# A change to a kernel

A Trainium2 kernel in raw Bass. Each change is traced through the code before it is run; then its result is given, and at the end why.

## The inputs

The reference program's inputs, by name, type and shape:

~~~text
x: float32 [2, 512, 1024]
ctx_4096: float32 [2, 1024, 1024]
L0_attn_Wqkv: float32 [1024, 768]
L0_attn_bqkv: float32 [768]
L0_attn_Wo: float32 [256, 1024]
L0_attn_bo: float32 [1024]
L0_xattn_x1_scale: float32 [1]
L0_xattn_x1_zp: float32 [1]
L0_xattn_x2_scale: float32 [1]
L0_xattn_x2_zp: float32 [1]
L0_ffn_c1_w: float32 [16, 1024]
L0_ffn_c2_w: float32 [3584, 16]
L0_ffn_w1: float32 [3584, 1024]
L0_ffn_w2t: float32 [3584, 1024]
~~~

## The kernel

This version passes the check below. Parts that the changes do not touch are left out, as marked.

~~~python
from contextlib import ExitStack
import concourse.bass as bass
from concourse import mybir
P = 128
F32 = mybir.dt.float32
F32R = mybir.dt.float32r
BF16 = mybir.dt.bfloat16
ALU = mybir.AluOpType
ACT = mybir.ActivationFunctionType
AX = mybir.AxisListType
KB = 1024
BANK = 512
U1_BANK = 4
# ... lines 14 to 20 stand in the diff
def job_order():
    both = lambda kind, a: [(kind, a, 0), (kind, a, 1)]
    jobs = both("T1", 0) + both("T1", 1) + both("T1", 2) + [("V", 0, 0)] + both("T1", 3)
    jobs += [("V", 0, 1), ("Q", 0, 0), ("R", 0), ("Q", 0, 1), ("R", 1), ("Q", 0, 2), ("Q", 0, 3), ("V", 1, 0)]
# ... lines 25 to 41 left out
PLAIN = 2
FIRST_ORDER = [(0, 0), (1, 0), (0, 1), (1, 1)]
PLAIN_ORDER = [(0, 1), (1, 1), (0, 0), (1, 0)]
FAST_ORDER = [(0, 0), (1, 1), (0, 1), (1, 0)]
C_BANK = {(0, 0): 4, (0, 1): 2, (1, 1): 1, (1, 0): 0}
FIRST_C_BANK = {(0, 0): 5, (1, 0): 0, (0, 1): 2, (1, 1): 1}
# ... lines 48 to 53 stand in the diff
def nth(*job):
    return JOBS.index(job)
def last_in(b):
# ... lines 57 to 59 left out
def nth_chain(rnd, t):
    return next(n for n, (r, first, count) in enumerate(CHAINS) if r == rnd and first <= t < first + count)
def decoder_layer(nc, x_in, xT_in, ctx_in, wqkv, bqk, bv, wo, bo, s1, z1, s2, z2, c1, c2, w1, w2, out):
    D = x_in.shape[2]
    NT = x_in.shape[0]
    NB = 2
    TB = NT // NB
    KD = D // P
    HD = wqkv.shape[3]
    DC = HD // P
    RANK = c1.shape[2]
    SLOTS = P // RANK
    BLK = 64
    NG = c2.shape[0]
    GH = c2.shape[2]
    GJ = GH // P
    SB = TB * P
    SCALE = 1.0 / 16.0
    assert (D, NT, HD, GH, SB, HD ** 0.5) == (1024, 8, 256, BANK // 2, BANK, 1 / SCALE)
    base = (nc.sbuf_base + 31) // 32 * 32
    def at(name, kb, shape, dt):
        t = nc.alloc_sbuf_tensor_at(name, shape, dt, offset=base + int(kb * KB))
        size = 2 if dt == BF16 else 4
        for d in shape[1:]:
            size *= d
        assert base + int(kb * KB) + size <= nc.sbuf_usable_end, name
        return t
    x = at("x", 0, [P, NT, D], F32)
    xT_hi = [at(f"xT_hi{b}", 32 + 32 * b, [P, KD, SB], F32R) for b in range(NB)]
    xT_lo = [at(f"xT_lo{b}", 48 + 32 * b, [P, KD, SB], F32R) for b in range(NB)]
    xT_raw = at("xT_raw", 80, [P, KD, SB], F32)
# ... lines 91 to 117 left out
    H = KD // 2
    T_hi = {n: at(f"T{n}_hi", 96 + 16 * i, [P, H, SB], F32R) for i, n in enumerate((1, 2, 4))}
    T_lo = {n: at(f"T{n}_lo", 104 + 16 * i, [P, H, SB], F32R) for i, n in enumerate((1, 2, 4))}
    h_hi = at("h_hi", 144, [P, GJ, NT * P], F32R)
    h_lo = at("h_lo", 152, [P, GJ, NT * P], F32R)
    w2_hi = at("w2_hi", 160, [P, GJ, D], F32R)
    w2_lo = at("w2_lo", 168, [P, GJ, D], F32R)
    lo_r11, lo_r12, lo_r21, lo_r22, cut_tmp, lo_A11, lo_S1, slot0, slot1, slot2 = (
        at(n, 176 + 2 * i, [P, H, P], F32R) for i, n in enumerate((
            "lo_r11", "lo_r12", "lo_r21", "lo_r22", "cut_tmp", "lo_A11", "lo_S1", "slot0", "slot1", "slot2")))
    r11, r12, r21, r22, tmp = (at(n, 176 + 2 * i, [P, H, P], F32) for i, n in enumerate((
        "r11", "r12", "r21", "r22", "tmp")))
    raws = (r11, r12, r21, r22)
    T_raw = {n: at(f"T{n}_raw", 104 + 16 * i, [P, H, SB], F32) for i, n in enumerate((1, 2, 4))}
    T_raw[3] = at("T3_raw", 80, [P, H, SB], F32)
    T3_part = at("T3_part", 64, [P, H, SB], F32)
# ... lines 134 to 139 stand in the diff
    bo_b = at("bo_b", 200, [P, D], F32)
    bv_b = at("bv_b", 204, [P, HD], F32)
    smalls = [206.0]
    def small(name, shape, dt):
        t = at(name, smalls[0], shape, dt)
        size = 2 if dt == BF16 else 4
        for d in shape[1:]:
            size *= d
        smalls[0] += (size + 31) // 32 * 32 / KB
# ... lines 149 to 155 stand in the diff
    order = small("order", [P, BLK], BF16)
    stats = small("stats", [P, NT, 12], F32)
    sdev = small("sdev", [P, NT], F32)
    mv = small("mv", [P, NT, 2], F32)
    rstd = small("rstd", [P, NT], F32)
    nmr = small("nmr", [P, NT], F32)
# ... lines 162 to 164 left out
    smax = small("smax", [P, NT], F32)
    nbias = small("nbias", [P, NT], F32)
    qmul = small("qmul", [P, NT], F32)
    qadd = small("qadd", [P, NT], F32)
    psum_row = small("psum_row", [P, NT], F32)
    q1_sum = small("q1_sum", [P, NT], F32)
# ... lines 171 to 176 left out
    with ExitStack() as ctx:
        banks = ctx.enter_context(nc.psum_tensor("bank", [P, 8 * BANK], F32))
        bank = [banks[:, i * BANK:(i + 1) * BANK] for i in range(8)]
# ... lines 180 to 184 left out
        q1T_bank = bank[7][:, :].bitcast(BF16)
        def sem(name):
            return ctx.enter_context(nc.semaphore(name))
        x_loaded = [sem(f"x_loaded{t}") for t in range(NT)]
# ... lines 189 to 196 left out
        r_loaded = [sem(f"r_loaded{i}") for i in range(4)]
        w2_loaded = [sem(f"w2_loaded{j}") for j in range(2)]
        stored = sem("stored")
# ... lines 200 to 205 stand in the diff
        hi_done = sem("hi_done")
        bank_free = sem("bank_free")
        vec = sem("vec")
# ... lines 209 to 234 left out
        q1T_done = sem("q1T_done")
# ... lines 236 to 249 left out
        comb_done = sem("comb_done")
        w2_hi_done = sem("w2_hi_done")
        w2_lo_done = sem("w2_lo_done")
# ... lines 253 to 259 stand in the diff
        pick_ready = sem("pick_ready")
        prod_done = sem("prod_done")
        p1_copied = sem("p1_copied")
        sum_done = sem("sum_done")
        hid_done = sem("hid_done")
# ... lines 265 to 268 left out
        def job_bank(*job):
            return bank[nth(*job) % RING]
# ... lines 271 to 274 left out
        def token_pair(p, h):
            return (slice(None), slice(4 * h, 4 * h + 4), slice(2 * p * P, 2 * (p + 1) * P))
        def on_act(rnd, t):
            return rnd == 2 or rnd == 1 and t < TB
        def nth_var(rnd, t):
            return t if rnd == 1 else TB + t
        def value_halves(b, i):
            first, second = (bank[7], job_bank("V", b, i)) if (b, i) == (0, 0) else 2 * (job_bank("V", b, i),)
            return first[:, 0:HD], second[:, HD:2 * HD]
        NU = 2 * NT
        PAIRS = NT // 2
        def cuts_before(g):
            if isinstance(g, int) and g < PLAIN:
                return 4 * g
            return (g - PLAIN) * 7 + 4 * PLAIN
        def fast(g, per, n):
            return (g - PLAIN) * per + (n + 1)
        def summed(g, name):
            return fast(g, len(SUMS), SUMS.index(name))
        def c_order(g):
            if isinstance(g, int) and g < PLAIN:
                return PLAIN_ORDER if g else FIRST_ORDER
            return FAST_ORDER
        def tile_order(g):
            first = isinstance(g, int) and g == 0
            return list(range(NT)) if first else list(range(TB, NT)) + list(range(TB))
        def c_bank(g, r, b):
            first = isinstance(g, int) and g == 0
            return (FIRST_C_BANK if first else C_BANK)[r, b]
        def pair_order(g):
            swapped = isinstance(g, int) and 0 < g < PLAIN
            return (2, 3, 0, 1) if swapped else (0, 1, 2, 3)
        def unit_banks(g):
            return FIRST_BANKS if isinstance(g, int) and g == 0 else UNIT_BANKS
        def last_unit_on(g, b):
            return max(p for p in range(NU) if unit_banks(g)[p] == b)
        def xT_block(a, b):
            return xT_hi[b][:, H * a:H * a + H, :], xT_lo[b][:, H * a:H * a + H, :]
        B11, B12, B21, B22 = xT_block(0, 0), xT_block(0, 1), xT_block(1, 0), xT_block(1, 1)
# ... lines 314 to 320 stand in the diff
            def load_x(*tiles):
                for t in tiles:
                    sp.dma_start(x[:, t, :], x_in[t]).then_inc(x_loaded[t], 16)
            def load_W(i, *halves):
                for h in halves:
                    k = slice(h * KD // 2, (h + 1) * KD // 2)
                    sp.dma_start(W_raw[:, i, k, :], wqkv[i][:, k, :]).then_inc(W_loaded[i][h], 16)
# ... lines 328 to 331 left out
            for dst, src in ((bqk_s[:, :], bqk), (bv_b[:, :], bv.partition_broadcast(P)),
                             (bo_b[:, :], bo.partition_broadcast(P))):
                sp.dma_start(dst, src).then_inc(bias_loaded, 16)
# ... lines 335 to 337 left out
            sp.dma_start(xT_raw[:, :, :], xT_in).then_inc(xT_loaded, 16)
            for i, src in enumerate((s1, z1, s2, z2)):
                sp.dma_start(qp[:, i:i + 1], src.partition_broadcast(P)).then_inc(qp_loaded, 16)
            sp.wait_ge(mm_done, nth("Q", 0, 3) + 1)
            for i in range(NB * KD):
                if i >= 4:
                    sp.wait_ge(q2_done, i - 3)
                sp.dma_start(ctx_slot[i % 4], ctx_in[i]).then_inc(ctx_loaded[i % 4], 16)
            def load_r(g, i):
                r, a = divmod(i, 2)
                sp.dma_start(raws[i][:, :, :].rearrange("p k m -> p (k m)"),
                             w1[g * GJ + r][:, a * BANK:(a + 1) * BANK]).then_inc(r_loaded[i], 16)
            def load_w2(g, j):
                sp.dma_start(w2_raw[:, j, :], w2[g * GJ + j]).then_inc(w2_loaded[j], 16)
            def load_c2(g):
                for i in range(SLOTS):
                    sp.dma_start(c2_raw[RANK * i:RANK * (i + 1), :], c2[g]).then_inc(c2_loaded, 16)
            sp.wait_ge(mm_done, nth("V", 1, 1) + 1)
            sp.dma_start(c1_raw[:, :, :], c1).then_inc(c1_loaded, 16)
            sp.wait_ge(mm_done, nth("O", 1, 1) + 1)
            for i in range(4):
                load_r(0, i)
            for j in range(GJ):
                load_w2(0, j)
            sp.wait_ge(mm_done, nth("CB", 1, 1) + 1)
# ... lines 363 to 379 stand in the diff
                t = tile_order(NG - 1)[p // 2]
                sp.wait_ge(unit_added, (NG - 1) * NU + p + 1)
                sp.dma_start(out[t], x[:, t, :]).then_inc(stored, 16)
            t = tile_order(NG - 1)[NT - 1]
            for n in range(2):
                c = slice(n * BANK, (n + 1) * BANK)
                sp.wait_ge(unit_added, (NG - 1) * NU + NU - 1 + n)
                sp.dma_start(out[t][:, c], x[:, t, c]).then_inc(stored, 16)
            sp.wait_ge(stored, 16 * (NT + 1))
        @block.gpsimd
        def _(pool):
            nc.gpsimd.memset(id_f[:, :], 0.0).then_inc(ident_zeroed, 1)
            pool.wait_ge(ident_zeroed, 1)
            nc.gpsimd.affine_select(out=id_f[:, :], in_=id_f[:, :], compare_op=ALU.not_equal, fill=1.0,
                                    base=0, pattern=[[-1, P]], channel_multiplier=1).then_inc(ident_ready, 1)
            for n, i in enumerate(W_ORDER):
                for h in range(2):
# ... lines 397 to 401 left out
                    nc.gpsimd.tensor_tensor(W_lo[:, i, k, :], W_raw[:, i, k, :], W_hi[:, i, k, :].bitcast(F32),
                                            ALU.subtract).then_inc(W_lo_done, 1)
            pool.wait_ge(bias_loaded, 48)
            def add_bo(*tiles):
                for t in tiles:
# ... lines 407 to 410 left out
                    nc.gpsimd.tensor_tensor(x[:, t, :], x[:, t, :], bo_b[:, :], ALU.add).then_inc(bo_added, 1)
            def lo_xT(p):
                for h in range(2):
                    pool.wait_ge(xT_hi_done, 2 * p + h + 1)
                    at_pair = token_pair(p, h)
                    nc.gpsimd.tensor_tensor(xT_lo[1][at_pair], xT_raw[at_pair], xT_hi[1][at_pair].bitcast(F32),
                                            ALU.subtract).then_inc(xT_lo_done, 1)
# ... lines 418 to 422 left out
            def add_q2(b, i):
                if i == 1:
                    if b == 0:
                        pool.wait_ge(bo_added, NT)
# ... lines 427 to 431 left out
                add = q2_sum[b][:, :].bitcast(F32) if i > 1 else q2[b][:, 0, :]
                nc.gpsimd.tensor_tensor(q2_sum[b][:, :], add, q2[b][:, i, :],
                                        ALU.add).then_inc(q2_summed if i == KD - 1 else summing, 1)
            def cut_Wo():
                pool.wait_ge(Wo_hi_done, 1)
                nc.gpsimd.tensor_tensor(Wo_lo[:, :, :], Wo_raw[:, :, :], Wo_hi[:, :, :].bitcast(F32),
                                        ALU.subtract).then_inc(Wo_lo_done, 1)
            def convert_ctx(*tiles):
                for i in tiles:
# ... lines 441 to 443 left out
                    nc.gpsimd.tensor_scalar(q2[i // KD][:, i % KD, :], ctx_slot[i % 4], -(ROUND + CENTRE), 1.0,
                                            ALU.add, ALU.mult).then_inc(q2_done, 1)
# ... lines 446 to 463 left out
            nc.gpsimd.tensor_tensor(odd, c1_wide.to_broadcast([P, KD, SLOTS // 2, RANK]), odd.bitcast(F32),
                                    ALU.subtract).then_inc(c1_done, 1)
            for i in range(1, KD):
                add_q2(1, i)
            def add_corr(t):
                pool.wait_ge(normed, TB + t + 1)
                pool.wait_ge(bank_free, nth("CB", t // TB, 1) + 1)
                nc.gpsimd.tensor_tensor(x[:, t, :], x[:, t, :], corr[:, t // TB, :], ALU.add).then_inc(corr_added, 1)
            def norm3(t):
# ... lines 473 to 475 left out
                nc.gpsimd.tensor_scalar(xn3[t % 4][:, :], x[:, t, :], rstd[:, t:t + 1], nmr[:, t:t + 1], ALU.mult,
                                        ALU.add).then_inc(normed3, 1)
            def lo_A(g, i, raw, hi, lo):
                pool.wait_ge(A_hi_done, cuts_before(g) + (i + 1))
                nc.gpsimd.tensor_tensor(lo[:, :, :], raw[:, :, :], hi[:, :, :].bitcast(F32), ALU.subtract).then_inc(A_lo_done, 1)
            def lo_w2(g, j):
                pool.wait_ge(w2_hi_done, g * GJ + (j + 1))
                nc.gpsimd.tensor_tensor(w2_lo[:, j, :], w2_raw[:, j, :], w2_hi[:, j, :].bitcast(F32), ALU.subtract).then_inc(w2_lo_done, 1)
# ... lines 484 to 486 left out
            def T_step(dst, a, b, op, half):
                k = slice(2 * half, 2 * half + 2)
                a, b = (v[:, k, :].bitcast(F32) for v in (a, b))
                nc.gpsimd.tensor_tensor(dst[:, k, :], a, b, op).then_inc(T_summing, 1)
# ... lines 491 to 496 left out
            def sum_T2(half):
                T_step(T_raw[2], B22[0], T_raw[1], ALU.subtract, half)
                T_step(T_raw[2], T_raw[2], B22[1], ALU.add, half)
            def sum_T4(half):
                T_step(T_raw[4], B21[0], T_raw[2], ALU.subtract, half)
                T_step(T_raw[4], T_raw[4], B21[1], ALU.add, half)
            def sum_T3(half):
                T_step(T3_part, B22[0], B12[0], ALU.subtract, half)
                T_step(T3_part, T3_part, B22[1], ALU.add, half)
                T_step(T_raw[3], T3_part, B12[1], ALU.subtract, half)
            def lo_T(n, half):
                pool.wait_ge(T_hi_done, 2 * (1, 2, 4, 3).index(n) + half + 1)
                k = slice(2 * half, 2 * half + 2)
                nc.gpsimd.tensor_tensor(T_lo[n][:, k, :], T_raw[n][:, k, :], T_hi[n][:, k, :].bitcast(F32),
                                        ALU.subtract).then_inc(T_lo_done, 1)
            plain_lo(0, 0)
# ... lines 513 to 519 stand in the diff
                plain_lo(0, i)
            for t in range(6, NT):
                norm3(t)
            lo_w2(0, 0)
            lo_w2(0, 1)
            pool.wait_ge(bank_free, NJ)
            pool.wait_ge(mm_done, nth("XA", NT - 1, 1) + 1)
# ... lines 527 to 537 left out
            lo_w2(1, 0)
            lo_w2(1, 1)
            lo_T(2, 0)
            lo_T(2, 1)
            pool.wait_ge(hid_done, 4 * (PLAIN - 1) + 2)
# ... lines 543 to 545 left out
            lo_T(4, 1)
            lo_T(3, 0)
            lo_T(3, 1)
# ... lines 549 to 554 stand in the diff
                combine(g, 0, tmp, r21, r22, ALU.add)
                lo_A(g, 0, r11, slot0, lo_A11)
                lo_A(g, 1, tmp, slot1, lo_S1)
                combine(g, 1, tmp, tmp, r11, ALU.subtract)
                combine(g, 2, r21, r11, r21, ALU.subtract)
                pool.wait_ge(r_loaded[1], g * 16 + 16)
# ... lines 561 to 571 stand in the diff
                n = nth_chain(rnd, t)
                s = slice(t, t + CHAINS[n][2])
                if on_act(rnd, t):
                    act.wait_ge(var_done, nth_var(rnd, s.stop - 1) + 1)
                else:
                    act.wait_ge(mv_done, s.stop if rnd == 0 else NT + s.stop - TB)
# ... lines 578 to 586 left out
            def norm(rnd, t):
# ... lines 588 to 594 left out
                dst = xn[:, t % 2, :]
                mul, add = (qmul, qadd) if rnd == 1 else (rstd, nmr)
# ... lines 597 to 617 left out
            def hi_Q(b, c):
# ... lines 619 to 621 left out
                dst = (q_hi if c < DC else k_hi)[b]
                nc.scalar.activation(dst[:, c % DC, :], job_bank("Q", b, c)[:, :], ACT.Identity,
                                     bias=bqk_s[:, c:c + 1], scale=1.0).then_inc(hi_done, 1)
            def hi_V(b, i):
# ... lines 626 to 628 left out
                if (b, i) == (0, 0):
                    for s, pv in enumerate(value_halves(0, 0)):
                        last = nc.scalar.activation(v_hi[0][:, s, :], pv, ACT.Copy)
                    last.then_inc(hi_done, 1)
# ... lines 633 to 657 left out
            def copy_q1T(t):
                act.wait_ge(q1T_done, t + 1)
# ... lines 660 to 663 left out
            def centre_q1(t):
# ... lines 665 to 669 left out
                if t >= 4:
                    act.wait_ge(q1T_done, t - 3)
# ... lines 672 to 675 left out
            def plain_hi(g, i):
                if i == 0:
                    if g == 0:
                        act.wait_ge(mm_done, nth("O", 1, 1) + 1)
                    else:
                        act.wait_ge(hid_done, 4 * g)
                act.wait_ge(r_loaded[i], 16 * g + 16)
                hi_A(g, i, raws[i], (slot0, slot1, slot2, cut_tmp)[i])
            def hi_w2(g, j):
                act.wait_ge(w2_loaded[j], g * 16 + 16)
                if isinstance(g, int) and g == 0:
                    act.wait_ge(mm_done, nth("XA", NT - 1, 1) + 1)
                nc.scalar.activation(w2_hi[:, j, :], w2_raw[:, j, :], ACT.Copy).then_inc(w2_hi_done, 1)
            def hi_T_sum(n, half):
                act.wait_ge(T_summing, {1: 3, 2: 8, 4: 12, 3: 17}[n] + {1: 3, 2: 2, 4: 2, 3: 3}[n] * half)
# ... lines 691 to 697 stand in the diff
                    act.wait_ge(mm_done, nth("U", 0) + 1)
                else:
                    act.wait_ge(u1_done, 1)
                nc.scalar.activation(u_stack[:, b * SB:(b + 1) * SB], u_bank[b][:, :], ACT.Copy).then_inc(u_hi_done, 1)
            def hi_h(g, r, b):
                if isinstance(g, int) and g < PLAIN:
                    act.wait_ge(hid_done, 4 * g + c_order(g).index((r, b)) + 1)
                else:
                    act.wait_ge(sum_done, summed(g, f"c{r + 1}{b + 1}"))
                nc.scalar.activation(h_hi[:, r, b * SB:(b + 1) * SB], bank[c_bank(g, r, b)][:, :],
                                     ACT.Relu).then_inc(h_hi_done, 1)
            def both(f, *a):
                f(*a, 0)
                f(*a, 1)
            act.wait_ge(eps_ready, 1)
# ... lines 713 to 838 left out
            act.wait_ge(score_done, PAIRS)
# ... lines 840 to 847 left out
            hi_w2(1, 0)
            hi_w2(1, 1)
# ... lines 850 to 852 left out
            with act.Fori(PLAIN, NG) as g:
                act.wait_ge(hid_done, g * 4)
                act.wait_ge(r_loaded[0], g * 16 + 16)
                hi_A(g, 0, r11, slot0)
                act.wait_ge(comb_done, fast(g, 4, 0))
                hi_A(g, 1, tmp, slot1)
                act.wait_ge(comb_done, fast(g, 4, 1))
                hi_A(g, 2, tmp, slot2)
# ... lines 861 to 874 stand in the diff
                for c in FAST_ORDER[1:]:
                    hi_h(g, *c)
        @block.vector
        def _(dve):
# ... lines 879 to 892 left out
            def mean_of(rnd, kind, t):
                dve.wait_ge(bank_free, nth(kind, t, 1) + 1)
                nc.vector.tensor_scalar(mean32[rnd][:, t:t + 1], row_sum[rnd][:, t:t + 1], -1.0 / (32 * D), None,
                                        ALU.mult).then_inc(mean_ready, 1)
            def norm_scale(rnd, t):
# ... lines 898 to 907 left out
                if rnd == 1:
                    nc.vector.tensor_scalar(qmul[:, s], rstd_ps[:, s], inv1, None, ALU.mult)
                    link(nc.vector.scalar_tensor_tensor(nmr_ps[:, s], mean, minus, rstd_ps[:, s], ALU.mult, ALU.mult))
                    nc.vector.tensor_scalar(qadd[:, s], nmr_ps[:, s], inv1, qp[:, 1:2], ALU.mult,
                                            ALU.add).then_inc(rstd_ready, 1)
                else:
                    nc.vector.reciprocal(rstd[:, s], root[:, s])
                    nc.vector.scalar_tensor_tensor(nmr[:, s], mean, minus, rstd_ps[:, s], ALU.mult,
                                                   ALU.mult).then_inc(rstd_ready, 1)
# ... lines 917 to 924 left out
            def norm_xT(p):
# ... lines 926 to 929 left out
                for h in range(2):
                    part = xT_raw[token_pair(p, h)]
                    link(nc.vector.tensor_tensor(part, part, scale, ALU.mult))
                    last = nc.vector.tensor_tensor(part, part, shift, ALU.add)
                    if h == 0:
                        last.then_inc(xT_normed, 1)
# ... lines 936 to 942 left out
            def lo_V(b, i):
                dve.wait_ge(mm_done, nth("V", b, i) + 1)
                if (b, i) == (0, 0):
                    for pv in value_halves(0, 0):
                        last = nc.vector.tensor_tensor(pv, pv, bv_b[:, :], ALU.add)
                    last.then_inc(vbias_added, 1)
                    dve.wait_ge(hi_done, nth_hi("V", 0, 0) + 1)
                    for s, pv in enumerate(value_halves(0, 0)):
                        last = nc.vector.tensor_tensor(v_lo[0][:, s, :], pv, v_hi[0][:, s, :].bitcast(F32), ALU.subtract)
# ... lines 952 to 954 left out
                nc.vector.tensor_tensor(
                    pv, pv, bv_b[:, :].rearrange("p (o d) -> p o d", o=1).to_broadcast([P, 2, HD]),
                    ALU.add).then_inc(vbias_added, 1)
# ... lines 958 to 960 left out
            def maxima(b):
                for i in range(TB):
# ... lines 963 to 965 left out
                    nc.vector.tensor_scalar(nbias[:, n:n + 1], smax[:, n:n + 1], -SCALE, None,
                                            ALU.mult).then_inc(nbias_ready, 1)
# ... lines 968 to 982 left out
            def add_WO(t):
                dve.wait_ge(bo_added, t + 1)
                dve.wait_ge(mm_done, nth("WO", t, 1) + 1)
                if on_act(1, t):
                    nc.vector.scalar_tensor_tensor(x[:, t, :], job_pair("WO", t), pinv[:, t:t + 1], x[:, t, :], ALU.mult,
                                                   ALU.add, accum_out=row_sum[1][:, t:t + 1]).then_inc(bank_free, 2)
                    mean_of(1, "WO", t)
                else:
                    nc.vector.scalar_tensor_tensor(x[:, t, :], job_pair("WO", t), pinv[:, t:t + 1], x[:, t, :], ALU.mult,
                                                   ALU.add).then_inc(bank_free, 2)
            def round_ctx(i):
                r = ctx_slot[i % 4]
                dve.wait_ge(ctx_scaled, i + 1)
                nc.vector.tensor_scalar(r, r, QMAX, ROUND, ALU.min, ALU.add).then_inc(ctx_rounded, 1)
            def round_q1(t):
                r = xn[:, t % 2, :]
                dve.wait_ge(normed, TB + t + 1)
                nc.vector.tensor_scalar(r, r, QMAX, ROUND, ALU.min, ALU.add).then_inc(q1_rounded, 1)
# ... lines 1001 to 1005 left out
            def row_biases():
                dve.wait_ge(q1_done, NT)
                nc.vector.tensor_scalar(rowbias[:, :], q1_sum[:, :], rb_mul, rb_add, ALU.mult,
                                        ALU.add).then_inc(rowbias_ready, 1)
# ... lines 1010 to 1025 left out
            def cut_c2(g, off=0):
                dve.wait_ge(c2_loaded, g * (16 * SLOTS) + 16 * SLOTS)
                half = slice(P // 2, P)
                link(nc.vector.tensor_copy(c2_stack[:, :], c2_raw[:, :]), off)
                nc.vector.tensor_tensor(c2_stack[half, :], c2_raw[half, :], c2_stack[half, :].bitcast(F32),
                                        ALU.subtract).then_inc(c2_done, 1)
            def late_c2():
                half = slice(P // 2, P)
                dve.wait_ge(c2_hi_done, 1)
                nc.vector.tensor_tensor(c2_stack[half, :], c2_raw[half, :], c2_stack[half, :].bitcast(F32),
                                        ALU.subtract).then_inc(c2_done, 1)
# ... lines 1037 to 1043 stand in the diff
                first = cmax[:, :].rearrange("p (b o) -> p b o", o=1).to_broadcast(wide)
                dve.wait_ge(score_done, g * PAIRS + (n + 1))
                link(nc.vector.tensor_reduce(bmax[:, :], sc, AX.X, ALU.max), off)
# ... lines 1047 to 1053 stand in the diff
                nc.vector.scalar_tensor_tensor(h_lo[:, r, s], bank[c_bank(g, r, b)][:, :], 0.0,
                                               h_hi[:, r, s].bitcast(F32), ALU.max, ALU.subtract).then_inc(h_lo_done, 1)
            def add_sum(dst, src, part):
# ... lines 1057 to 1085 stand in the diff
                c = slice(n * BANK, (n + 1) * BANK)
                dve.wait_ge(unit_done, g * NU + (p + 1))
                if isinstance(g, int) and g == 0:
                    if p == 0:
                        dve.wait_ge(rowbias_ready, 1)
                        dve.wait_ge(normed3, NT)
                    nc.vector.scalar_tensor_tensor(x[:, t, c], bank[unit_banks(g)[p]][:, :], rowbias[:, t:t + 1],
                                                   x[:, t, c], ALU.add, ALU.add).then_inc(unit_added, 1)
                else:
                    nc.vector.tensor_tensor(x[:, t, c], bank[unit_banks(g)[p]][:, :], x[:, t, c],
                                            ALU.add).then_inc(unit_added, 1)
# ... lines 1097 to 1134 left out
            nc.vector.scalar_tensor_tensor(rb_add, rb_mul, float(D), d1, ALU.mult, ALU.mult).then_inc(qp_ready, 1)
# ... lines 1136 to 1147 left out
            nc.vector.tensor_copy(id_b[:, :], id_f[:, :]).then_inc(id_b_ready, 1)
# ... lines 1149 to 1158 left out
            nc.vector.tensor_scalar(ones_r[:, :], id_f[:, :], 0.0, 1.0, ALU.mult, ALU.add).then_inc(ones_r_ready, 1)
# ... lines 1160 to 1210 left out
            cut_c2(0)
            row_biases()
            dve.wait_ge(order_ready, 1)
# ... lines 1214 to 1221 stand in the diff
            lo_h(0, 1, 0)
            pick_first(0, 2)
            pick_first(0, 3)
            dve.wait_ge(score_done, PAIRS)
# ... lines 1226 to 1251 left out
            for g in range(1, PLAIN):
                unit_sums(g - 1)
                dve.wait_ge(score_done, g * PAIRS + PAIRS)
# ... lines 1255 to 1261 left out
            with dve.Fori(PLAIN, NG - 1) as g:
                off = (g - PLAIN) * links
                dve.wait_ge(score_done, g * PAIRS + PAIRS)
# ... lines 1265 to 1273 left out
        def _(pe):
# ... lines 1275 to 1280 left out
            def split_mm(dst, pairs, between=lambda n: None, open_ended=False):
                for n, ((ah, al), (bh, bl)) in enumerate(pairs):
# ... lines 1283 to 1285 left out
                    last = nc.tensor.matmul(dst, al, bh, start=False, stop=n == len(pairs) - 1 and not open_ended)
                return last
            def transpose_norm(rnd, t):
# ... lines 1289 to 1292 left out
                for h in range(2):
                    job = ("T1" if rnd == 0 else "T3", t, h)
                    take_bank(*job)
                    for k in range(4):
                        c = slice((4 * h + k) * P, (4 * h + k + 1) * P)
                        src = xn3[t % 4][:, c] if rnd == 2 else xn[:, t % 2, c]
                        last = nc.tensor.transpose(job_bank(*job)[:, k * P:(k + 1) * P], src, id_f[:, :])
                    last.then_inc(mm_done, 1)
            def spread_rows(p):
                pe.wait_ge(rstd_ready, nth_chain(0, TB) + 1)
                take_bank("R", p)
                for s, rows in enumerate((rstd, nmr)):
                    for i in range(2):
                        t, c = TB + 2 * p + i, (2 * s + i) * P
                        last = nc.tensor.transpose(job_bank("R", p)[:, c:c + P],
                                                   rows[:, t:t + 1].to_broadcast([P, P]), id_f[:, :])
                last.then_inc(mm_done, 1)
            def first_values(between):
# ... lines 1311 to 1327 left out
                for s in range(2):
                    made("T1", s, 1)
                    for k in range(KD):
                        last = nc.tensor.matmul(out[s], xT_lo[0][:, k, cols[s]], W_hi[:, 2, k, :], start=False,
# ... lines 1332 to 1343 left out
            def project_v(b, i, halfway=lambda: None):
# ... lines 1345 to 1348 left out
                for s in range(2):
# ... lines 1350 to 1355 left out
                    last = split_mm(job_bank("V", b, i)[:, s * HD:(s + 1) * HD],
# ... lines 1357 to 1367 left out
            def transpose_probs(b, i):
                take_bank("PT", b, i)
                pe.wait_ge(exp_done, b * TB + i + 1)
                for k in range(TB):
                    last = nc.tensor.transpose(job_bank("PT", b, i)[:, k * P:(k + 1) * P],
# ... lines 1373 to 1401 left out
            def transpose_q1(t):
# ... lines 1403 to 1405 left out
                for k in range(KD):
                    last = nc.tensor.transpose(q1T_bank[:, k * P:(k + 1) * P], q1[:, t % 4, k * P:(k + 1) * P],
                                               id_b[:, :])
                last.then_inc(q1T_done, 1)
            def quantised_product(t):
# ... lines 1411 to 1415 left out
                for n in range(2):
                    take_bank("XA", t, n)
                    for k in range(KD):
                        last = nc.tensor.matmul(job_bank("XA", t, n)[:, :], q1T[:, t % 2, k, :],
                                                q2[t // TB][:, k, n * BANK:(n + 1) * BANK],
                                                start=k == 0, stop=k == KD - 1)
                    last.then_inc(mm_done, 1)
            def rank_projection(b):
# ... lines 1424 to 1429 left out
                for part in (xT_hi, xT_lo):
# ... lines 1431 to 1434 left out
                    for k in range(KD):
                        last = nc.tensor.matmul(u_bank[b][:, :], c1_cut[:, k].rearrange("p s r -> p (s r)"),
                                                part[b][:, k, :], start=k == 0 and part is xT_hi,
                                                stop=k == KD - 1 and part is xT_lo)
                last.then_inc(u1_done if b else mm_done, 1)
            def score_pair(g, n):
                if n == 0:
                    pe.wait_ge(c2_done, g + 1)
                if isinstance(g, int) and g == 0:
# ... lines 1444 to 1448 left out
                    if n >= 2:
                        pe.wait_ge(pick_ready, n - 1)
                else:
                    pe.wait_ge(pick_ready, g * PAIRS + (n - 1))
                for s in range(2):
                    t = 2 * pair_order(g)[n] + s
                    last = nc.tensor.matmul(score_bank[n % 2][:, s * GH:(s + 1) * GH], u_stack[:, t * P:(t + 1) * P],
                                            c2_stack[:, :], start=True, stop=True)
                last.then_inc(score_done, 1)
            def product(dst, hi, lo, B, first, closed=False, between=lambda n: None):
                B_hi, B_lo = B
                for k in range(H):
                    between(k)
                    nc.tensor.matmul(dst, hi[:, k, :], B_hi[:, k, :], start=first and k == 0, stop=False)
# ... lines 1463 to 1479 stand in the diff
                else:
                    before = g - 1
                    pe.wait_ge(unit_added, before * NU + (last_unit_on(before, b) + 1))
            def plain_hidden(g, r, b, between=lambda n: None, opened=False):
                dst = bank[c_bank(g, r, b)][:, :]
                if not opened:
                    hidden_bank(g, c_bank(g, r, b))
                for a in range(2):
                    i = 2 * r + a
                    pe.wait_ge(A_lo_done, cuts_before(g) + i + 1)
                    last = product(dst, (slot0, slot1, slot2, cut_tmp)[i], (lo_A11, lo_r12, lo_r21, lo_r22)[i], xT_block(a, b),
                                   a == 0 and not opened, a == 1 and opened, lambda k: between(H * a + k))
                if opened:
                    last.then_inc(hid_done, 1)
            def fast_hidden(g):
# ... lines 1495 to 1498 left out
                product(bank[0][:, :], slot0, lo_A11, B11, True, True).then_inc(prod_done, 1)
# ... lines 1500 to 1502 left out
                product(bank[2][:, :], slot1, lo_S1, (T_hi[1], T_lo[1]), True, True).then_inc(prod_done, 1)
                hidden_bank(g, 1)
                cut_ready(2)
                pe.wait_ge(T_lo_done, 4)
# ... lines 1507 to 1527 stand in the diff
                if b in banks[:p]:
                    before = max(q for q in range(p) if banks[q] == b)
                    pe.wait_ge(unit_added, g * NU + (before + 1))
                elif b in [c_bank(g, *c) for c in c_order(g)]:
                    pe.wait_ge(h_lo_done, g * 4 + ([c_bank(g, *c) for c in c_order(g)].index(b) + 1))
                elif b == 3 and not (isinstance(g, int) and g < PLAIN):
                    pe.wait_ge(sum_done, summed(g, "v22"))
# ... lines 1535 to 1538 left out
            def outputs(g, last_group=False):
                for p in range(NU):
# ... lines 1541 to 1546 left out
                    dst = bank[unit_banks(g)[p]][:, :]
                    for j in range(GJ):
                        if p == 0:
                            pe.wait_ge(w2_lo_done, g * GJ + (j + 1))
                        nc.tensor.matmul(dst, h_hi[:, j, m], w2_hi[:, j, c], start=j == 0, stop=False)
                        nc.tensor.matmul(dst, h_hi[:, j, m], w2_lo[:, j, c], start=False, stop=False)
                        last = nc.tensor.matmul(dst, h_lo[:, j, m], w2_hi[:, j, c], start=False, stop=j == GJ - 1)
                    last.then_inc(unit_done, 1)
# ... lines 1555 to 1619 left out
            score_pair(0, 0)
            score_pair(0, 1)
            transpose_norm(2, 6)
# ... lines 1623 to 1629 stand in the diff
            hidden_mask(0, 0, 1)
            hidden_mask(0, 1, 1)
            for g in range(1, PLAIN):
# ... lines 1633 to 1635 left out
                hidden_mask(g, *PLAIN_ORDER[0])
                hidden_mask(g, *PLAIN_ORDER[1])
                pe.wait_ge(pick_ready, g * PAIRS + PAIRS)
                for c in PLAIN_ORDER[2:]:
                    hidden_bank(g, c_bank(g, *c))
                    opening_mask(g, *c)
# ... lines 1642 to 1649 left out
def kernel(x, ctx_4096, L0_attn_Wqkv, L0_attn_bqkv, L0_attn_Wo, L0_attn_bo, L0_xattn_x1_scale, L0_xattn_x1_zp,
# ... lines 1651 to 1656 left out
    B, S, D = x.shape
    HD = D // 4
# ... lines 1659 to 1684 left out
~~~

## The check

Each version is built for the chip and then run in the instruction-level simulator with its race detector on. The run must end, and the outputs must be finite and agree with the reference within bounds. A version can fail by a data race, a semaphore race, a deadlock, NaN or inf, wrong values, a read of memory that it has not written, or a refusal by the build. The simulator fills memory that was never written with NaN and refuses most reads of bytes that still belong to an earlier tile.

## Change 1, to the kernel above

~~~diff
--- before.py
+++ after.py
@@ -14,7 +14,7 @@
 RING = 6
 EPS = 1e-5
 WARM = 44
-FLOOR = -2.0 ** 120
+PICK_STEP = 2.0 ** 120
 ROUND = 12582912.0
 QMAX = 255.0
 CENTRE = 128.0
@@ -48,6 +48,7 @@
 FIRST_BANKS = [3, 4, 5, 0, 2, 1, 3, 4, 5, 0, 2, 1, 3, 4, 5, 0]
 UNIT_BANKS = [5, 3, 4, 1, 2, 0, 5, 3, 4, 1, 2, 0, 5, 3, 4, 1]
 SUMS = ("u2", "u4", "c11", "u7", "v22", "c22", "c12", "c21")
+PRODS, MASKED = 3, 3
 CHAINS = [(0, 0, 1), (0, 1, 1), (0, 2, 2), (0, 4, 4), (1, 0, 2), (1, 2, 2), (1, 4, 2), (1, 6, 2), (2, 0, 2), (2, 2, 2), (2, 4, 2), (2, 6, 2)]
 W_ORDER = (2, 0, 1)
 HI_KINDS = ("T1", "Q", "V", "PT", "O", "T3")
@@ -134,6 +135,8 @@
     w2_raw = at("w2_raw", 168, [P, GJ, D], F32)
     sums = at("sums", 144, [P, 2, GJ, NT * P], F32)
     pick = at("pick", 196, [P, NT, GH], BF16)
+    pick_pair = at("pick_pair", 196, [P, 2, 2, GH], BF16)
+    mask_T = [at("mask_T0", 198, [P, TB, GJ, P], BF16), at("mask_T1", 150, [P, TB, GJ, P], BF16)]
     u_stack = at("u_stack", 200, [P, NT * P], F32R)
     c2_raw = at("c2_raw", 204, [P, GH], F32)
     c2_stack = at("c2_stack", 205, [P, GH], F32R)
@@ -149,7 +152,6 @@
         return t
     id_f = small("id_f", [P, P], F32)
     id_b = small("id_b", [P, P], BF16)
-    floor_b = id_b
     bqk_s = small("bqk_s", [P, 2 * DC], F32)
     consts = small("consts", [P, 3], F32)
     eps, eps_root, uncentre = (consts[:, i:i + 1] for i in range(3))
@@ -200,6 +202,7 @@
         ident_zeroed = sem("ident_zeroed")
         ident_ready = sem("ident_ready")
         id_b_ready = sem("id_b_ready")
+        order_counted = sem("order_counted")
         order_ready = sem("order_ready")
         qp_ready = sem("qp_ready")
         mm_done = sem("mm_done")
@@ -253,7 +256,8 @@
         T_summing = sem("T_summing")
         T_hi_done = sem("T_hi_done")
         T_lo_done = sem("T_lo_done")
-        floor_ready = sem("floor_ready")
+        mask_loaded = [sem(f"mask_loaded{b}") for b in range(NB)]
+        masked = sem("masked")
         c2_done = sem("c2_done")
         c2_hi_done = sem("c2_hi_done")
         score_done = sem("score_done")
@@ -314,7 +318,11 @@
         T_hi[3], T_lo[3] = B12
         u7, u4 = sums[:, 0, 1, 0:SB], sums[:, 1, 1, 0:SB]
         u2, p1 = sums[:, 0, 0, SB:], sums[:, 1, 0, SB:]
-        v22 = sums[:, 1, 1, SB:]
+        u4_masked = p1
+        def mask_of(r, b):
+            return mask_T[b][:, :, r, :]
+        def by_tile(part):
+            return part.rearrange("p (t m) -> p t m", t=TB)
         block = ctx.enter_context(nc.Block())
         @block.sync
         def _(sp):
@@ -363,17 +371,33 @@
             load_c2(0)
             sp.wait_ge(c2_done, 1)
             load_c2(1)
-            def next_group(g, last):
+            def turn_mask(g, n):
+                sp.wait_ge(pick_ready, g * PAIRS + (n + 1))
+                sp.wait_ge(hid_done, 4 * PLAIN)
+                half = slice(2 * (n % 2), 2 * (n % 2) + 2)
+                sp.dma_start_transpose(mask_T[n // 2][:, half, :, :].rearrange("p t r m -> p (t r) m"),
+                                       pick_pair[:, n % 2, :, :].rearrange("p t h -> p (t h)")
+                                       ).then_inc(mask_loaded[n // 2], 16)
+            def next_group(g, last, masks=True):
                 sp.wait_ge(hid_done, g * 4 + 4)
                 for i in (2, 3, 0, 1):
                     load_r(g + 1, i)
                 if not last:
                     sp.wait_ge(c2_done, g + 2)
                     load_c2(g + 2)
+                if masks:
+                    sp.wait_ge(masked, fast(g + 1, MASKED, -1))
+                    turn_mask(g + 1, 0)
+                    turn_mask(g + 1, 1)
                 sp.wait_ge(unit_done, g * NU + NU)
                 for j in range(GJ):
                     load_w2(g + 1, j)
-            with sp.Fori(0, NG - 2) as g:
+                if masks:
+                    turn_mask(g + 1, 2)
+                    turn_mask(g + 1, 3)
+            for g in range(PLAIN - 1):
+                next_group(g, False, masks=False)
+            with sp.Fori(PLAIN - 1, NG - 2) as g:
                 next_group(g, False)
             next_group(NG - 2, True)
             for p in range(1, NU - 2, 2):
@@ -513,7 +537,9 @@
             for t in range(NT):
                 add_corr(t)
             nc.gpsimd.iota(order[:, :], pattern=[[-1, BLK]], base=BLK, channel_multiplier=0,
-                           allow_small_or_imprecise_dtypes=True).then_inc(order_ready, 1)
+                           allow_small_or_imprecise_dtypes=True).then_inc(order_counted, 1)
+            pool.wait_ge(order_counted, 1)
+            nc.gpsimd.tensor_scalar(order[:, :], order[:, :], PICK_STEP, 0.0, ALU.mult, ALU.add).then_inc(order_ready, 1)
             for t in range(6):
                 norm3(t)
             for i in range(1, 4):
@@ -549,6 +575,9 @@
             def combine(g, n, dst, a, b, op):
                 nc.gpsimd.tensor_tensor(dst[:, :, :], a[:, :, :], b[:, :, :], op).then_inc(comb_done, 1)
                 pool.wait_ge(comb_done, fast(g, 4, n))
+            def add_mask(g, dst, part, r, b):
+                pool.wait_ge(mask_loaded[b], (g - PLAIN) * 32 + 32)
+                nc.gpsimd.tensor_tensor(by_tile(dst), by_tile(part), mask_of(r, b), ALU.add).then_inc(masked, 1)
             with pool.Fori(PLAIN, NG) as g:
                 pool.wait_ge(r_loaded[2], g * 16 + 16)
                 pool.wait_ge(r_loaded[3], g * 16 + 16)
@@ -561,11 +590,17 @@
                 combine(g, 3, r11, r12, tmp, ALU.subtract)
                 lo_A(g, 2, tmp, slot2, cut_tmp)
                 lo_A(g, 3, r12, slot0, lo_r12)
+                lo_w2(g, 0)
                 lo_A(g, 4, r21, slot1, lo_r21)
-                lo_w2(g, 0)
+                pool.wait_ge(sum_done, summed(g, "u2"))
+                add_mask(g, p1, p1, 0, 0)
                 lo_A(g, 5, r11, slot2, lo_r11)
+                pool.wait_ge(sum_done, summed(g, "c11"))
+                add_mask(g, u4_masked, u4, 0, 1)
+                lo_A(g, 6, r22, slot0, lo_r22)
+                pool.wait_ge(sum_done, summed(g, "u7"))
+                add_mask(g, u7, u7, 1, 0)
                 lo_w2(g, 1)
-                lo_A(g, 6, r22, slot0, lo_r22)
         @block.scalar
         def _(act):
             def roots(rnd, t):
@@ -691,7 +726,7 @@
                 k = slice(2 * half, 2 * half + 2)
                 nc.scalar.activation(T_hi[n][:, k, :], T_raw[n][:, k, :], ACT.Copy).then_inc(T_hi_done, 1)
             def copy_p1(g):
-                act.wait_ge(prod_done, fast(g, 4, 0))
+                act.wait_ge(prod_done, fast(g, PRODS, 0))
                 nc.scalar.activation(p1, bank[0][:, :], ACT.Copy).then_inc(p1_copied, 1)
             def hi_u(b):
                 if b == 0:
@@ -861,14 +896,14 @@
                 copy_p1(g)
                 act.wait_ge(r_loaded[1], g * 16 + 16)
                 hi_A(g, 3, r12, slot0)
-                act.wait_ge(prod_done, fast(g, 4, 1))
+                hi_w2(g, 0)
+                act.wait_ge(prod_done, fast(g, PRODS, 1))
                 act.wait_ge(comb_done, fast(g, 4, 2))
                 hi_A(g, 4, r21, slot1)
-                hi_w2(g, 0)
-                act.wait_ge(prod_done, fast(g, 4, 2))
+                hi_w2(g, 1)
+                act.wait_ge(prod_done, fast(g, PRODS, 2))
                 act.wait_ge(comb_done, fast(g, 4, 3))
                 hi_A(g, 5, r11, slot2)
-                hi_w2(g, 1)
                 hi_h(g, 0, 0)
                 act.wait_ge(r_loaded[3], g * 16 + 16)
                 hi_A(g, 6, r22, slot0)
@@ -1037,7 +1072,9 @@
             def pick_first(g, n, off=0):
                 i = pair_order(g)[n]
                 sc = score_bank[n % 2][:, :].rearrange("p (b w) -> p b w", w=BLK)
-                pk = pick[:, 2 * i:2 * i + 2, :].rearrange("p t (b w) -> p (t b) w", w=BLK)
+                plain = isinstance(g, int) and g < PLAIN
+                pk = pick[:, 2 * i:2 * i + 2, :] if plain else pick_pair[:, n % 2, :, :]
+                pk = pk.rearrange("p t (b w) -> p (t b) w", w=BLK)
                 wide = [P, BANK // BLK, BLK]
                 od = order[:, :].rearrange("p (o w) -> p o w", o=1).to_broadcast(wide)
                 top = bmax[:, :].rearrange("p (b o) -> p b o", o=1).to_broadcast(wide)
@@ -1047,7 +1084,11 @@
                 link(nc.vector.tensor_tensor(sc, sc, top, ALU.is_equal), off)
                 link(nc.vector.tensor_tensor(sc, sc, od, ALU.mult), off)
                 link(nc.vector.tensor_reduce(cmax[:, :], sc, AX.X, ALU.max), off)
-                nc.vector.tensor_tensor(pk, sc, first, ALU.not_equal).then_inc(pick_ready, 1)
+                if not plain and n >= 2:
+                    dve.wait_ge(mask_loaded[0], (g - PLAIN) * 32 + 16 * (n - 1))
+                elif not plain and not (isinstance(g, int) and g == PLAIN):
+                    dve.wait_ge(mask_loaded[1], (g - PLAIN) * 32 - 16 * (1 - n))
+                nc.vector.tensor_tensor(pk, sc, first, ALU.subtract).then_inc(pick_ready, 1)
             def lo_h(g, r, b):
                 dve.wait_ge(h_hi_done, g * 4 + (c_order(g).index((r, b)) + 1))
                 s = slice(b * SB, (b + 1) * SB)
@@ -1057,29 +1098,32 @@
                 return nc.vector.tensor_tensor(dst, bank[src][:, :], part, ALU.add).then_inc(sum_done, 1)
             def make_u2(g):
                 dve.wait_ge(p1_copied, fast(g, 1, 0))
-                dve.wait_ge(prod_done, fast(g, 4, 2))
+                dve.wait_ge(prod_done, fast(g, PRODS, 2))
                 add_sum(u2, 1, p1)
                 dve.wait_ge(sum_done, summed(g, "u2"))
             def make_u4(g):
                 add_sum(u4, 2, u2)
             def make_c11(g):
                 dve.wait_ge(hid_done, g * 4 + 1)
+                dve.wait_ge(masked, fast(g, MASKED, 0))
                 add_sum(bank[4][:, :], 4, p1)
             def make_u7(g):
-                dve.wait_ge(prod_done, fast(g, 4, 3))
+                dve.wait_ge(hid_done, g * 4 + 2)
                 add_sum(u7, 3, u2)
             def make_v22(g):
-                dve.wait_ge(sum_done, summed(g, "u7"))
-                add_sum(v22, 3, u4)
+                add_sum(bank[1][:, :], 3, u4)
             def make_c12(g):
                 dve.wait_ge(hid_done, g * 4 + 3)
-                add_sum(bank[2][:, :], 2, u4)
+                dve.wait_ge(masked, fast(g, MASKED, 1))
+                add_sum(bank[2][:, :], 2, u4_masked)
             def make_c22(g):
-                dve.wait_ge(hid_done, g * 4 + 2)
                 dve.wait_ge(sum_done, summed(g, "v22"))
-                add_sum(bank[1][:, :], 1, v22)
+                dve.wait_ge(mask_loaded[1], (g - PLAIN) * 32 + 32)
+                nc.vector.tensor_tensor(by_tile(bank[1][:, :]), by_tile(bank[1][:, :]), mask_of(1, 1),
+                                        ALU.add).then_inc(sum_done, 1)
             def make_c21(g):
                 dve.wait_ge(hid_done, g * 4 + 4)
+                dve.wait_ge(masked, fast(g, MASKED, 2))
                 add_sum(bank[0][:, :], 0, u7)
             def add_unit(g, p):
                 t, n = tile_order(g)[p // 2], p % 2
@@ -1214,8 +1258,6 @@
             pick_first(0, 0)
             lo_T(2, 6)
             lo_T(2, 7)
-            dve.wait_ge(q1T_done, NT)
-            nc.vector.tensor_scalar(floor_b[:, :], id_f[:, :], FLOOR, None, ALU.mult).then_inc(floor_ready, 1)
             pick_first(0, 1)
             lo_u(1)
             lo_h(0, 0, 0)
@@ -1463,17 +1505,17 @@
                     nc.tensor.matmul(dst, hi[:, k, :], B_lo[:, k, :], start=False, stop=False)
                     last = nc.tensor.matmul(dst, lo[:, k, :], B_hi[:, k, :], start=False, stop=closed and k == H - 1)
                 return last
-            def hidden_mask(g, r, b, alone=False):
+            def hidden_mask(g, r, b):
                 pe.wait_ge(pick_ready, g * PAIRS + (pair_order(g).index(2 * b + 1) + 1))
                 for i in range(TB):
                     last = nc.tensor.matmul(bank[c_bank(g, r, b)][:, i * P:(i + 1) * P],
-                                            pick[:, TB * b + i, r * P:(r + 1) * P], floor_b[:, :], start=alone,
-                                            stop=alone or i == TB - 1)
+                                            pick[:, TB * b + i, r * P:(r + 1) * P], id_b[:, :], start=False,
+                                            stop=i == TB - 1)
                 last.then_inc(hid_done, 1)
             def opening_mask(g, r, b):
                 for i in range(TB):
                     nc.tensor.matmul(bank[c_bank(g, r, b)][:, i * P:(i + 1) * P],
-                                     pick[:, TB * b + i, r * P:(r + 1) * P], floor_b[:, :], start=i == 0, stop=False)
+                                     pick[:, TB * b + i, r * P:(r + 1) * P], id_b[:, :], start=i == 0, stop=False)
             def hidden_bank(g, b):
                 if isinstance(g, int) and g == 0:
                     pe.wait_ge(bank_free, last_in(b) + 1)
@@ -1507,21 +1549,17 @@
                 product(bank[1][:, :], slot2, cut_tmp, (T_hi[2], T_lo[2]), True, True).then_inc(prod_done, 1)
                 hidden_bank(g, 4)
                 cut_ready(3)
-                product(bank[4][:, :], slot0, lo_r12, B21, True)
-                hidden_mask(g, 0, 0)
-                pe.wait_ge(sum_done, summed(g, "u4"))
-                hidden_mask(g, 1, 1, alone=True)
-                opening_mask(g, 0, 1)
-                pe.wait_ge(p1_copied, fast(g, 1, 0))
-                opening_mask(g, 1, 0)
+                product(bank[4][:, :], slot0, lo_r12, B21, True, True).then_inc(hid_done, 1)
                 hidden_bank(g, 3)
                 cut_ready(4)
                 pe.wait_ge(T_lo_done, 8)
-                product(bank[3][:, :], slot1, lo_r21, (T_hi[3], T_lo[3]), True, True).then_inc(prod_done, 1)
+                product(bank[3][:, :], slot1, lo_r21, (T_hi[3], T_lo[3]), True, True).then_inc(hid_done, 1)
                 cut_ready(5)
-                product(bank[2][:, :], slot2, lo_r11, B22, False, True).then_inc(hid_done, 1)
+                pe.wait_ge(sum_done, summed(g, "u4"))
+                product(bank[2][:, :], slot2, lo_r11, B22, True, True).then_inc(hid_done, 1)
                 cut_ready(6)
-                product(bank[0][:, :], slot0, lo_r22, (T_hi[4], T_lo[4]), False, True).then_inc(hid_done, 1)
+                pe.wait_ge(p1_copied, fast(g, 1, 0))
+                product(bank[0][:, :], slot0, lo_r22, (T_hi[4], T_lo[4]), True, True).then_inc(hid_done, 1)
             def take_unit_bank(g, p):
                 banks = unit_banks(g)
                 b = banks[p]
@@ -1623,7 +1661,6 @@
             transpose_norm(2, 7)
             plain_hidden(0, 1, 0)
             rank_projection(1)
-            pe.wait_ge(floor_ready, 1)
             plain_hidden(0, 0, 1, within({0: [(hidden_mask, 0, 0), (hidden_mask, 1, 0)],
                                           4: [(score_pair, 2)], 6: [(score_pair, 3)]}))
             plain_hidden(0, 1, 1)
~~~

### Trace

1. The diff, in its order.
 - FLOOR is replaced by PICK_STEP = 2^120. PRODS and MASKED are both 3.
 - New SBUF names: pick_pair at 196 KB, mask_T0 at 198, mask_T1 at 150. floor_b and v22 go; u4_masked is p1.
 - Semaphores order_counted, mask_loaded[0..1] and masked are added; floor_ready is removed.
 - SP gains turn_mask, two DMA transposes per mask half, and next_group is split by `masks`.
 - Pool scales order and gains add_mask three times per fast group; lo_w2 moves.
 - ACT: prod_done counts 3 per group, hi_w2 moves.
 - DVE: pick_first writes pick_pair for fast groups and subtracts; make_* waits change; v22 lands in bank 1.
 - PE: masks use id_b; fast groups lose their mask matmuls; the products for banks 4, 2 and 0 become standalone.

2. Values. order holds 64..1, now times 2^120, so at most 2^126, finite and exact in bf16. The score is turned to 0/1, multiplied by order, and `ALU.subtract` of the maximum gives 0 at the first maximum and at most -2^120 elsewhere. Added to a hidden value, Relu gives 0. No inf arises: -2^126 times 1 or 0 stays finite. The in-place scaling waits for order_counted 1, which closes the Pool read-after-write.

3. Plain groups. id_b is built behind id_b_ready and is no longer overwritten by a floor, so dropping `pe.wait_ge(floor_ready, 1)` leaves no unwritten operand. `pick` is still written for g < 2.

4. Addresses. pick covers 196..200 KB; pick_pair is 2*2*256*2 = 2 KB, so 196..198; mask_T0 is 4*2*128*2 = 2 KB, so 198..200. u_stack starts at 200. mask_T1 is 150..152, the same bytes as h_hi[:, 1, SB:]. Other aliases: u7 148..150, u2 146..148, p1 154..156, u4 156..158. Does the transpose into mask_T0 hit pick tiles 4..7 in use by group 1? `sp.wait_ge(hid_done, 4 * PLAIN)` = 8 comes after group 1's last mask matmul. Pick n=0 of group 2 overwriting pick tiles 0..3 is on DVE; the lines that order that against hid_done are partly left out.

5. Transpose legality. The source is [128, 512] bf16, destination [128, 4, 128] in SBUF, issued from SP. Both are 2-byte and aligned, and all transposes come from one queue, so the two-stream corruption does not arise. Columns 128 each map to (t, r), matching mask_of(r, b).

6. PE and prod_done. Products 0, 1, 2 increment prod_done (banks 0, 2, 1): three. Banks 4, 3, 2, 0 increment hid_done four times. Bank 2 is rewritten after u4, which read it; bank 0 after p1_copied. Bank 1 is written by v22 after u2 read it on the same engine. These close.

7. SP order. For g = 1, `fast(2, 3, -1)` = 0, so masks 0 and 1 of group 2 go after pick_ready 9 and 10. Masks 2 and 3 wait for unit_done 32, then pick_ready 11 and 12. Picks 2 and 3 need only mask_loaded[0], so no cycle is seen. For g = 2 the masked wait is 3, after both mask_T0 readers (adds 0 and 2).

8. mask_loaded counts. turn_mask(2, 0) and turn_mask(2, 1) both end in `.then_inc(mask_loaded[n // 2], 16)` with n // 2 = 0. Between them SP waits only for pick_ready 10, not for mask_loaded[0]. DVE performs pick 1 independently of DMA 0, so both can be in flight. Is any wait placed between the counts? Yes: pick n=2 does `dve.wait_ge(mask_loaded[0], (g - PLAIN) * 32 + 16 * (n - 1))`, which is 16 on the first fast group, 48 on the next.

9. What the 16 is meant to prove is that DMA 0 has finished reading pick_pair[:, 0], which pick 2 overwrites next. The Trainium skill's DMA page says completion is not FIFO on an issuing engine, and that two DMAs in flight on one semaphore can fill each other's count. So 16 can be met by a mixture of increments. Does anything hold DMA 1 behind that wait? DVE issues pick 1 before pick 2, and SP's DMA 1 needs only pick 1. Nothing does. The same shape does not exist in the printed waits of the old code: r_loaded and ctx_loaded are one semaphore per slot, and bias_loaded 48 and c2_loaded 128 are full totals.

10. mask_loaded[1]. c22 waits for (g-2)*32+32, both halves. Pick 0 of g = 3 waits for 16 and pick 1 for 32. Those two are covered if c22 of group 2 preceded them on DVE; the exact loop order is left out. The wait in step 8 has no such earlier full wait for its own trip.

11. mask_T1 readers. Pool's add_mask(g, u4_masked, u4, 0, 1) waits for sum_done c11 (3 on the first trip) and reads the r=0 parts of 150..152. ACT's hi_h(g, 1, 1) writes all of 150..152 after sum_done c22 (6). make_c22 waits for v22 and mask_loaded[1]; before it DVE has seen masked 1 only, since the wait for masked 2 stands in make_c12, the seventh sum. u7 needs hid_done g*4+2, hence only A_lo for cut 4, which Pool issues before its first add_mask.

12. Could ACT know of the second add by itself? Its printed waits are prod_done, comb_done, r_loaded and sum_done c11; the hi_A body is left out. PE's cut_ready(6) would prove it, but c22 does not depend on it. So a second fault, an unordered Pool read against an ACT write, stands on the printed lines too.

13. p1 and u7 adds. add_mask(p1) follows sum u2, whose reader of p1 was u2; c11 waits for masked 1. u4_masked overwrites p1 after c11. u7 is masked after sum u7, and c21 waits for masked 3. v22 reads unmasked u4, which stays intact. These close.

14. Ranking. The partial wait on mask_loaded[0] is met first, in the picks for group 2, while group 1 is finishing. The mask_T1 conflict follows inside group 2. If two transposes on one queue were accepted as ordered, the mask_T1 data race would be the report instead. The forecast is a semaphore race on mask_loaded[0].

Verdict before the run: it fails with a semaphore race (chance of passing: 10 in 100).

### Result

The version failed with a semaphore race.

~~~text
SemaphoreRace: DVE (I-1937) waits for semaphore $188 mask_loaded0 >= 16, which can be met by SP (I-320) (incremented it to 16) and also by SP (I-325) (incremented it to 32): on hardware the wait may pass after either.
~~~

## Trying a fix

Steps 8 and 9 found it: DVE I-1937 is pick 2's wait for 16; SP I-320 and I-325 are likely turn_mask's first two transposes. SP must collect each half's first count before issuing its second, for mask_loaded[1] too. Steps 11 and 12's overwrite needs c22 behind masked 2.

~~~diff
--- before.py
+++ after.py
@@ -376,4 +376,6 @@
                 sp.wait_ge(hid_done, 4 * PLAIN)
                 half = slice(2 * (n % 2), 2 * (n % 2) + 2)
+                if n % 2 == 1:
+                    sp.wait_ge(mask_loaded[n // 2], (g - PLAIN) * 32 + 16)
                 sp.dma_start_transpose(mask_T[n // 2][:, half, :, :].rearrange("p t r m -> p (t r) m"),
                                        pick_pair[:, n % 2, :, :].rearrange("p t h -> p (t h)")
@@ -1120,4 +1122,5 @@
                 dve.wait_ge(sum_done, summed(g, "v22"))
                 dve.wait_ge(mask_loaded[1], (g - PLAIN) * 32 + 32)
+                dve.wait_ge(masked, fast(g, MASKED, 1))
                 nc.vector.tensor_tensor(by_tile(bank[1][:, :]), by_tile(bank[1][:, :]), mask_of(1, 1),
                                         ALU.add).then_inc(sum_done, 1)
~~~

Each second transpose now starts after the first one's 16, so its increments are ordered after those that the partial waits count. The new SP wait depends only on a transpose already issued. Holding c22 for masked 2 orders Pool's read of mask_T1 before ACT's write; that add needs c11 and cut 5, neither of which needs c22, so no cycle appears. The left-out loop bodies and DVE order remain the main risk. Chance of passing: 77 in 100.

The patched version passed the check.

The pass confirms the whole patch; no run tested either hunk alone, and it was not run on a chip. It cures the reported fault and gives up the overlap of a half-mask's two transposes. "SP must collect" is too strong: one semaphore per transpose would do. c22 itself needs no `masked` 2; only ACT's later write does. The second race and the message's instruction names were inferred.

## Why change 1 failed

The rule: when several DMAs add to one semaphore and a wait asks for a partial total that no earlier wait has already covered, an increment that the wait does not count is safe only when ordered after the wait, or after the increments that it counts. The Trainium skill's DMA page gives the hardware side: two DMAs in flight on one semaphore can fill each other's count.

Before the change, PE matmuls read `pick` directly, so no DMA read stood behind this reuse. A chip could be harmed: pick 2 might overwrite mask data still being read (not run).

The trace in hindsight. The forecast of the first verdict was right. Steps 8 and 9 decided it. Step 8's "SP waits only for pick_ready 10" is false: `hid_done` 8 is waited for too, though already met. Step 12's "printed waits are prod_done, comb_done, r_loaded and sum_done c11" is false: `hid_done` g * 4 and `w2_loaded` are printed as well; neither proves the second add. Step 9's "c2_loaded 128" is the code's 16 * SLOTS with the RANK of 16 that the input shapes give. Step 4's "Pick n=0 of group 2 overwriting pick tiles 0..3" is false: pick n=0 writes `pick_pair[:, 0]`, 1 KB, which is tiles 0 and 1; pick n=1 writes tiles 2 and 3. Steps 4, 10 and 12 lean on left-out lines. The second fault of steps 11 and 12 was never reported; the patched version closes it through the new `masked` wait in `make_c22`, which `hi_h` inherits through `sum_done`. How the failing version would run past the first fault was not run.

To carry over. When several DMAs add to one semaphore and a wait asks for a partial total that no earlier wait has already covered, check that every increment which the wait does not count is ordered after the wait, or after the increments that it counts; otherwise the count does not say which DMA finished.
